# A change to a kernel

A Trainium2 kernel in raw Bass. Each change is traced through the code before it is run; then its result is given, and at the end why.

## The inputs

From the reference program:

~~~python
kernel_name = 'mk_decoder_preln_d2_seqx_r8_b9bcc6'
~~~

The reference program's inputs, by name, type and shape:

~~~text
x: float32 [4, 512, 128]
ctx_1024: float32 [4, 77, 128]
mask_BxS2_bf0: bool [4, 77]
L0_attn_W_qkv: float32 [3, 16, 8, 128]
L0_attn_W_o: float32 [128, 128]
L0_xattn_Wq: float32 [128, 1024]
L0_xattn_Wk: float32 [128, 1024]
L0_xattn_Wv: float32 [128, 1024]
L0_xattn_Wo: float32 [1024, 128]
L0_xattn_ln_g: float32 [128]
L0_xattn_ln_b: float32 [128]
L0_ffn_w_gate: float32 [128, 8]
L0_ffn_w_g: float32 [8, 128, 176]
L0_ffn_w_u: float32 [8, 128, 176]
L0_ffn_w_d: float32 [8, 176, 128]
L1_attn_Wq: float32 [128, 128]
L1_attn_Wkv: float32 [256, 128]
L1_attn_Wproj: float32 [128, 128]
L1_attn_bproj: float32 [128]
L1_xattn_Wk: float32 [128, 128]
L1_xattn_Wv: float32 [128, 128]
L1_xattn_bv: float32 [128]
L1_xattn_Wq: float32 [128, 128]
L1_xattn_bq: float32 [128]
L1_xattn_Wo: float32 [128, 128]
L1_xattn_bo: float32 [128]
L1_ffn_keys: float32 [16, 128]
L1_ffn_w1: float32 [16, 512, 128]
L1_ffn_b1: float32 [16, 512]
L1_ffn_w2: float32 [16, 128, 512]
L1_ffn_b2: float32 [16, 128]
L1_ffn_rw: float32 [16, 128]
L1_ffn_rb: float32 [16]
~~~

## The kernel

This version passes the check below. Parts that the changes do not touch are left out, as marked.

~~~python
from contextlib import ExitStack
import numpy as np
import concourse.bass as bass
from concourse import mybir
F32, BF16, F16 = mybir.dt.float32, mybir.dt.bfloat16, mybir.dt.float16
F32R = mybir.dt.float32r
U8, I32 = mybir.dt.uint8, mybir.dt.int32
BYTES = {F32: 4, F32R: 4, BF16: 2, F16: 2}
ALU = mybir.AluOpType
ACT = mybir.ActivationFunctionType
AX = mybir.AxisListType
P = 128
B, S, D = 4, 512, 128
T = S // P
H = 16
DK = D // H
S2 = 77
DH = 64
VW = 96
E0, M0, K0 = 8, 176, 2
# ... lines 21 to 27 stand in the diff
GRID = 16.0
MAGIC = 1536.0
QLO, QHI = MAGIC - 128.0, MAGIC + 127.0
VHALF = T * H * (P + DK) // 2
VSTRIDE = H * (P + DK)
UNITS = T * H
SLOTS = 2
ROUNDS = B // SLOTS
STAGES = "ABCDEF"
PIECES = {st: {} for st in STAGES}
def _place(stage, step, *piece):
    PIECES[stage].setdefault(step, []).append(piece)
# ... lines 40 to 52 left out
for _n, _p in enumerate("TQKV"):
# ... lines 54 to 63 left out
_place("C", 9, "C", 1, "gateT")
_place("C", 14, "C", 0, "Y")
_place("C", 16, "D", 0, "xq")
_place("C", 17, "D", 0, "T")
_place("C", 18, "D", 0, "Q")
_place("C", 19, "D", 0, "K")
_place("C", 20, "D", 0, "V")
_place("C", 26, "C", 1, "Y")
# ... lines 72 to 98 stand in the diff
    at = 0
    for name, w in widths:
        table[name] = at
        at += w
    return at
CF_COLS = _columns(CF, [("ident", P), ("rope_q", S), ("rope_k", P), ("rope_ks", P), ("kcausal", P),
                        ("headmask", H), ("before", E1 * E1)])
CB_COLS = _columns(CB, [("ident", P), ("causal", P), ("spread0", MT0 * P), ("spread1", E1 * P)])
# ... lines 107 to 126 left out
    put(f, CF, "before", np.tile((e[None, :] < e[:, None]).astype(np.float32).reshape(1, -1), (P, 1)))
# ... lines 128 to 137 left out
def decoder(nc, x, ctx_tok_d, mask_t, const_f, const_b, w_first, w_small, b_wq, b_wk, b_wv, b_wo,
            c_g, c_u, c_d, f_w1, f_w2, out):
    with ExitStack() as stack:
        def sb(name, shape, dt=F32):
            return stack.enter_context(nc.sbuf_tensor(name, shape, dt))
        def sem(name):
            return stack.enter_context(nc.semaphore(name))
        bank = [stack.enter_context(nc.psum_tensor(f"bank{i}", [P, 512], F32)) for i in range(8)]
        cf = sb("cf", [P, CF_COLS])
        ident = cf[:, CF["ident"]:CF["ident"] + P]
# ... lines 148 to 152 left out
        before = cf[:, CF["before"]:CF["before"] + E1 * E1].rearrange("p (e j) -> p e j", e=E1)
# ... lines 154 to 157 left out
        spread1 = cb[:, CB["spread1"]:CB["spread1"] + E1 * P]
# ... lines 159 to 178 left out
        bqE = sb("bqE", [P, P])
        boE = small[:, SW["boE"]:SW["boE"] + D]
        keysF = small[:, SW["keysF"]:SW["keysF"] + E1]
        rwF = small[:, SW["rwF"]:SW["rwF"] + E1]
        rbF = small[:, SW["rbF"]:SW["rbF"] + E1]
# ... lines 184 to 192 stand in the diff
        padbias_r = sb("padbias_r", [P, SLOTS])
        X = sb("X", [P, SLOTS, T, D])
        xnT = sb("xnT", [P, SLOTS, S])
# ... lines 196 to 201 left out
        C = sb("C", [P, SLOTS, D])
        Cn = sb("Cn", [P, SLOTS, D])
        CT = sb("CT", [P, SLOTS, P])
# ... lines 205 to 210 left out
        Vmd = masked_v[:, 0:T * VSTRIDE // 2].bitcast(BF16).rearrange("p (t c) -> p t c", t=T)
# ... lines 212 to 217 left out
        OTn = sb("OTn", [P, 2, P])
        kt1 = sb("kt1", [P, 2, P])
# ... lines 220 to 227 stand in the diff
        rank = sb("rank", [P, T, E1])
        gmax = sb("gmax", [P, T])
# ... lines 230 to 235 left out
        GT = sb("GT", [P, SLOTS, S], BF16)
        xsq = sb("xsq", [P, D])
        x2 = sb("x2", [P, T])
# ... lines 239 to 242 left out
        zq = sb("zq", [P, 2, P], BF16)
        kpT = sb("kpT", [P, SLOTS, P])
# ... lines 245 to 255 stand in the diff
            def at(shape, dt):
                n = int(np.prod(shape[1:])) * BYTES[dt] // 4
                view = region[:, used[0]:used[0] + n]
                used[0] += n
                if dt not in (F32, F32R):
                    view = view.bitcast(dt)
                if len(shape) == 3:
                    view = view.rearrange("p (a b) -> p a b", b=shape[2])
                if len(shape) == 4:
# ... lines 265 to 271 stand in the diff
            xn = sb_over("xn", [P, SLOTS, T, D])
            shared_acf = sb_over("shared_acf", [P, ACF])
            shared_bd = sb_over("shared_bd", [P, BD])
# ... lines 275 to 282 stand in the diff
        at = carver(shared_acf)
        QT = at([P, SLOTS, S], F32)
        KT = at([P, SLOTS, S], F32)
        Vtok = at([P, T, D], F32)
        Pa = at([P, 3, S], F32)
        PTa = at([P, 3, S], F32)
        at = carver(shared_acf)
        sS = at([P, 2, S], F32)
        tS = at([P, 2, S], F32)
        hid0 = at([P, 3, S], F32)
# ... lines 293 to 301 stand in the diff
        th = at([P, 2, S], F32)
        PTb = at([P, 3, S], F32)
        at = carver(shared_bd)
        xh = ph = at([P, S], F16)
        xq = at([P, S], BF16)
        xqT = at([P, S], BF16)
        QTd = at([P, SLOTS, S], BF16)
        KTd = at([P, SLOTS, S], BF16)
        Vq = at([P, SLOTS, T, D], BF16)
        y16 = at([P, 3, S], F16)
        Ed = at([P, 3, S], F32)
        Pb = at([P, 3, S], BF16)
        PTd = at([P, 3, S], BF16)
# ... lines 315 to 338 stand in the diff
        def rounded(j):
            return (rs["d_y16v"], j // 3 + 1) if j % 3 == 2 else (rs["d_y16"], j + 1 - (j + 1) // 3)
        with nc.Block() as block:
            @block.sync
            def _(sp):
                sp.dma_start(cf[:], const_f).then_inc(ld_const, 16)
                sp.dma_start(cb[:], const_b).then_inc(ld_const, 16)
                sp.dma_start(first[:], w_first).then_inc(ld_const, 16)
                sp.dma_start(X[:], x[0]).then_inc(ld_x, 16)
# ... lines 348 to 386 left out
            def _(pe):
# ... lines 388 to 390 left out
            def _(act):
# ... lines 392 to 394 left out
        with nc.Fori(0, ROUNDS) as rnd:
            with nc.Block() as block:
# ... lines 397 to 408 stand in the diff
                        sp.wait_ge(rs["x_done"], s + 1)
                        sp.dma_start(out[rnd * SLOTS + s], X[:, s]).then_inc(rs[f"stored{s}"], 16)
                    for s in range(SLOTS):
                        sp.wait_ge(rs[f"stored{s}"], 16)
                        sp.dma_start(X[:, s], x[rnd + 1, :, s]).then_inc(rs["ld_next"], 16)
                    sp.wait_ge(rs["ld_c"], 16)
                    sp.wait_ge(rs["ld_next"], 16 * SLOTS)
                @block.tensor
                def _(pe):
                    mm, tr = nc.tensor.matmul, nc.tensor.transpose
                    pe.wait_ge(ld_const, 48)
                    pe.wait_ge(ld_small, 2 * 16)
                    def piece(stage, s, name):
# ... lines 422 to 424 left out
                        b7, b7h = bank[7], bf_bank(7)
                        if name == "T":
                            pe.wait_ge(*((rs["xq_ready"], s + 1) if stage == "D" else
                                         (rs["xn_ready"], ln_no(stage, s) + 1)))
                        if name == "ctx":
                            pe.wait_ge(rs["cn_ready"], s + 1)
                        if name in ("V0", "K0"):
# ... lines 432 to 442 stand in the diff
                            pe.wait_ge(rs["piece_free"], n)
                        if name == "T" and stage == "D":
                            for t in range(T):
                                last = tr(b7h[:, t * P:t * P + P], xq[:, t * P:t * P + P], ident_b)
                        elif name == "T":
                            for t in range(T):
                                last = tr(b7[:, t * P:t * P + P], xn[:, s, t, :], ident)
                        elif name in "QK":
                            w, rhs = (wA, xnT[:, s, :]) if stage == "A" else (wD, xqT[:])
                            o = D * (name == "K")
                            last = mm(b7[:], w[:, o:o + D], rhs, start=True, stop=True)
# ... lines 454 to 461 left out
                        elif name in ("V0", "V1"):
                            o = 512 * int(name[1])
                            last = mm(b7[:], CnT[:, s, :], wBv[:, o:o + 512], start=True, stop=True)
                        elif name[0] == "K":
                            for j in range(2):
                                h = 2 * int(name[1:]) + j
                                o = h * 3 * DH
                                mm(b7[:, j * P:j * P + P], wBk[:, o:o + P], CnT[:, s, :], start=True, stop=True)
                                last = mm(b7[:, 256 + j * P:256 + j * P + P], wBk[:, o + DH:o + DH + P], CnT[:, s, :],
                                          start=True, stop=True)
                        elif name == "kv":
                            mm(b7[:, 0:P], wE[:, 0:D], CT[:, s, :], start=True, stop=True)
                            last = mm(b7[:, P:2 * P], wE[:, D:2 * D], CT[:, s, :], start=True, stop=True)
# ... lines 475 to 480 stand in the diff
                                last = mm(b7[:, t * E:t * E + E], xnT[:, s, t * P:t * P + P], w[:], start=True, stop=True)
                        elif name == "gateT":
                            g = Gs0 if stage == "C" else Gs1
                            for t in range(T):
                                last = tr(b7h[:, t * P:t * P + P], g[:, t, :], ident_b)
                        elif name == "Y":
                            y = yT[:] if stage == "C" else acc[:, s, :]
                            for t in range(T):
                                last = tr(b7[:, t * P:t * P + P], y[:, t * P:t * P + P], ident)
                        last.then_inc(rs["piece_full"], 1)
                    def pieces(stage, i):
                        for p in PIECES[stage].get(i, []):
                            piece(*p)
# ... lines 494 to 615 left out
                    for i in range(STEPS["D"]):
# ... lines 617 to 634 left out
                        if 0 <= j < 2 * UNITS:
# ... lines 636 to 644 left out
                            for k in range(T):
                                last = mm(bank[4 + g % 2][:, 0:P], Vmd[:, k, h * P:h * P + P],
                                          PTd[:, j % 3, k * P:k * P + P], start=False,
                                          stop=(h == H - 1 and k == T - 1))
                            last.then_inc(rs["d_pv"], 1)
                        j = i - 11
                        if j >= 0 and j % H == H - 1:
                            g = j // H
                            pe.wait_ge(rs["d_zq"], g + 1)
                            mm(bank[4 + g % 2][:, P:2 * P], zq[:, g % 2, :], wD[:, 3 * D:4 * D], start=True,
# ... lines 655 to 717 stand in the diff
                    av = nc.scalar.activation
                    def piece(stage, s, name):
                        b7, b7h = bank[7], bf_bank(7)
                        n = NTH.get((stage, s, name))
                        full, free = rs["piece_full"], rs["piece_free"]
                        if name == "gate2":
                            act.wait_ge(rs["glog_ready"], 2 * (stage == "F") + s + 1)
                            E = E0 if stage == "C" else E1
# ... lines 726 to 764 left out
                        elif name in ("V0", "V1"):
# ... lines 766 to 769 left out
                            av(Vx[:, o:o + 8, 0:DH], b7[:].rearrange("p (h d) -> p h d", d=DH),
                               ACT.Copy).then_inc(free, 1)
                        elif name == "kv":
                            act.wait_ge(full, n + 1)
                            av(kpT[:, s, :], b7[:, 0:P], ACT.Copy, scale=float(D) ** -0.5)
# ... lines 775 to 782 stand in the diff
                    def pieces(stage, i):
                        for p in PIECES[stage].get(i, []):
                            piece(*p)
                    for p in FIRST:
                        piece(*p)
                    for i in range(STEPS["A"]):
# ... lines 789 to 831 left out
                    for i in range(STEPS["C"]):
                        if i < SLOTS * MT0:
# ... lines 834 to 836 left out
                            av(sS[:, i % 2, :], bank[i % 2][:], ACT.Silu).then_inc(rs["c_silu"], 1)
                        j = i - 2
                        if 0 <= j < SLOTS * MT0 and j % MT0 == MT0 - 1:
# ... lines 840 to 845 stand in the diff
                            if i >= 3:
                                act.wait_ge(rs["d_exp"], i - 2)
                            av(y16[:, i % 3, :], score[i % 3][:], ACT.Copy, bias=MAGIC,
                               scale=DSCALE).then_inc(rs["d_y16"], 1)
                        j = i - 2
                        if 0 <= j < 2 * UNITS:
                            act.wait_ge(rs["d_clip"], j + 1)
                            if j >= 3:
# ... lines 854 to 899 stand in the diff
                    v = nc.vector
                    steps = [0]
                    def chain(ins):
                        steps[0] += 1
                        ins.then_inc(rs["vec_step"], 1)
                        dve.wait_ge(rs["vec_step"], steps[0])
                    def stats(s, tiles, signal):
                        for t in tiles:
                            last = v.bn_stats(st6[:, s, t, :], X[:, s, t, :])
                        chain(last)
                        for t in tiles:
                            last = v.bn_aggr(mv[:, s, t, :], st6[:, s, t, :])
                        if signal:
                            last.then_inc(rs["stats_ready"], 1)
                    def piece(stage, s, name):
# ... lines 915 to 929 left out
                        elif name == "xq":
# ... lines 931 to 935 left out
                            chain(v.tensor_scalar(xh[:], xh[:], QLO, QHI, ALU.max, ALU.min))
                            v.tensor_scalar(xq[:], xh[:], -MAGIC, None, ALU.add).then_inc(rs["xq_ready"], 1)
                            dve.wait_ge(rs["xq_ready"], s + 1)
                        elif stage == "D" and name in "QKV":
                            dve.wait_ge(free, n + 1)
                            chain(v.tensor_scalar(ph[:], ph[:], QLO, QHI, ALU.max, ALU.min))
                            dst = {"Q": QTd[:, s, :], "K": KTd[:, s, :],
# ... lines 943 to 948 stand in the diff
                            if stage == "F":
                                dve.wait_ge(rs["piece_free"], NTH["F", s, "T"] + 1)
                                dve.wait_ge(rs["x2_ready"], (s + 1) * T)
                                v.tensor_tensor(xTl[:, s, :], xnT[:, s, :], xTh[:, s, :], ALU.subtract) \
                                    .then_inc(rs["f_xl"], 1)
                            dve.wait_ge(full, n + 1)
                            if stage == "C":
                                v.tensor_copy(L, b7[:, 0:T * E].rearrange("p (t e) -> p t e", e=E)).then_inc(free, 1)
                            else:
                                for t in range(T):
                                    last = v.scalar_tensor_tensor(L[:, t, :], b7[:, t * E:t * E + E], x2[:, t:t + 1],
# ... lines 960 to 974 left out
                        elif name == "gate2":
                            E, K, G = (E0, K0, Gs0) if stage == "C" else (E1, K1, Gs1)
# ... lines 977 to 991 left out
                        elif name == "Y":
                            dve.wait_ge(full, n + 1)
                            xs = X[:, s].rearrange("p t d -> p (t d)")
                            v.tensor_tensor(xs, xs, b7[:], ALU.add).then_inc(free, 1)
                            dve.wait_ge(free, n + 1)
                            if stage == "C":
                                stats(s, range(T), True)
                            else:
                                v.tensor_copy(orin[:, 0:1], ssum[:, 0, 0:1]).then_inc(rs["x_done"], 1)
# ... lines 1001 to 1006 stand in the diff
                        chain(v.bn_stats(cst6[:, s, :], C[:, s, :]))
                        v.bn_aggr(cmv[:, s, :], cst6[:, s, :]).then_inc(rs["cstats_ready"], 1)
                    for p in FIRST:
                        piece(*p)
                    for i in range(STEPS["A"]):
                        if i in (0, UNITS + 4):
                            s = i // UNITS
                            dve.wait_ge(rs["piece_free"], NTH["A", s, "V"] + 1)
# ... lines 1015 to 1056 left out
                    for i in range(STEPS["B"]):
# ... lines 1058 to 1063 left out
                        if j >= 0 and j % 2 == 1 and j < SLOTS * H:
# ... lines 1065 to 1072 left out
                            for k in range(2):
                                ins = v.tensor_tensor(On[:, 4 * k:4 * k + 4, :], O[k][:, :, 0:DH],
# ... lines 1075 to 1103 left out
                    for i in range(STEPS["D"]):
# ... lines 1105 to 1124 left out
                        if 0 <= j < 2 * UNITS:
                            dve.wait_ge(rs["d_exp"], j + 1)
# ... lines 1127 to 1132 stand in the diff
                            if j >= 3:
                                dve.wait_ge(rs["d_pv"], j - 2)
                            v.tensor_copy(PTd[:, j % 3, :], bf_bank(2 + j % 2)[:, 0:S]).then_inc(rs["d_ptc"], 1)
                        j = i - 9
                        if j >= 0 and j % H == H - 1:
                            g = j // H
                            dve.wait_ge(rs["d_pv"], j + 1)
# ... lines 1140 to 1146 left out
                        if j >= 0 and j % H == H - 1:
# ... lines 1148 to 1150 left out
                            v.scalar_tensor_tensor(X[:, s, t, :], bank[4 + g % 2][:, P:2 * P], GRID ** -2, X[:, s, t, :],
                                                   ALU.mult, ALU.add).then_inc(rs["d_xadd"], 1)
                            dve.wait_ge(rs["d_xadd"], g + 1)
# ... lines 1154 to 1178 stand in the diff
                            dve.wait_ge(rs["f_hi"], j + 1)
                            if j >= 3:
# ... lines 1181 to 1205 stand in the diff
                def _(pool):
                    g = nc.gpsimd
                    steps = [0]
                    def chain(ins):
                        steps[0] += 1
                        ins.then_inc(rs["pool_step"], 1)
                        pool.wait_ge(rs["pool_step"], steps[0])
                    def norm(stage, s):
                        pool.wait_ge(rs["stats_ready"], ln_no(stage, s) + 1)
                        mean, var = mv[:, s, :, 0], mv[:, s, :, 1]
                        chain(g.tensor_scalar(ve[:, s, :], var, 1.0, EPS, ALU.mult, ALU.add))
                        chain(g.tensor_tensor(rstd[:, s, :], ve[:, s, :], neghalf[:], ALU.pow))
                        if stage == "B":
                            chain(g.tensor_tensor(v2[:, s, :], var, rstd[:, s, :], ALU.mult))
                            chain(g.tensor_tensor(v2[:, s, :], v2[:, s, :], rstd[:, s, :], ALU.mult))
                            chain(g.tensor_scalar(v2[:, s, :], v2[:, s, :], 1.0, EPS, ALU.mult, ALU.add))
                            chain(g.tensor_tensor(v2[:, s, :], v2[:, s, :], neghalf[:], ALU.pow))
                            chain(g.tensor_tensor(rstd[:, s, :], rstd[:, s, :], v2[:, s, :], ALU.mult))
                        chain(g.tensor_tensor(nmr[:, s, :], mean, rstd[:, s, :], ALU.mult))
                        chain(g.tensor_scalar(nmr[:, s, :], nmr[:, s, :], -1.0, 0.0, ALU.mult, ALU.add))
                        for t in range(T):
                            last = g.tensor_scalar(xn[:, s, t, :], X[:, s, t, :], rstd[:, s, t:t + 1],
                                                   nmr[:, s, t:t + 1], ALU.mult, ALU.add)
                        last.then_inc(rs["xn_ready"], 1)
# ... lines 1230 to 1267 left out
                    def grid_probs(j):
# ... lines 1269 to 1273 left out
                        g.tensor_scalar(Pb[:, j % 3, :], Ed[:, j % 3, :], drin[:, j % 4:j % 4 + 1], 8.0,
                                        ALU.mult, ALU.add).then_inc(rs["d_p4"], 1)
# ... lines 1276 to 1281 stand in the diff
                        if i >= 4:
                            pool.wait_ge(rs["d_s"], i - 3)
                        g.tensor_scalar(Qmd[:, i % 4, :], QTd[:, s, qt * P:qt * P + P], headmask[:, h:h + 1], 1.0,
                                        ALU.mult, ALU.mult).then_inc(rs["d_qm"], 1)
                        grid_probs(i - 7)
# ... lines 1287 to 1308 stand in the diff
                        g.tensor_scalar(hh[:, i % 3, :], hid1[:, i % 2, :], 1.0, 1.0, ALU.mult,
                                        ALU.mult).then_inc(rs["f_hi"], 1)
# ... lines 1311 to 1359 left out
~~~

## The check

Each version is built for the chip and then run in the instruction-level simulator with its race detector on. The run must end, and the outputs must be finite and agree with the reference within bounds. A version can fail by a data race, a semaphore race, a deadlock, NaN or inf, wrong values, a read of memory that it has not written, or a refusal by the build. The simulator fills memory that was never written with NaN and refuses most reads of bytes that still belong to an earlier tile.

## Change 1, to the kernel above

~~~diff
--- before.py
+++ after.py
@@ -21,7 +21,7 @@
 E1, M1, K1 = 16, 512, 4
 MT0 = E0 * M0 // P
 FT1 = M1 // P
-WRING = 2
+WRING = 3
 EPS = 1e-5
 CAP = 30.0
 NEG = -1e30
@@ -72,27 +72,34 @@
 for _n, _p in enumerate("TQKV"):
     _place("D", 30 + 3 * _n, "D", 1, _p)
 _place("D", 26, "D", 1, "xq")
-_place("D", 100, "E", 0, "T")
-_place("E", 2, "E", 1, "T")
-_place("E", 10, "F", 0, "T")
-_place("E", 10, "F", 0, "x2")
-_place("E", 11, "F", 0, "gate")
-_place("E", 12, "F", 0, "gate2")
-_place("E", 13, "F", 0, "gateT")
-_place("E", 14, "F", 1, "T")
-_place("E", 14, "F", 1, "x2")
-_place("E", 15, "F", 1, "gate")
-_place("E", 16, "F", 1, "gate2")
-_place("E", 17, "F", 1, "gateT")
-_place("F", 130, "F", 0, "Y")
-_place("F", 134, "F", 1, "Y")
+for _i, _p in ((86, "T"), (87, "scores"), (88, "exp"), (89, "probs"), (90, "turn"), (91, "out")):
+    _place("D", _i, "E", 0, _p)
+for _i, _p in ((104, "T"), (104, "x2"), (105, "gate"), (108, "gate2"), (113, "gateT")):
+    _place("D", _i, "F", 0, _p)
+for _i, _p in ((3, "T"), (4, "scores"), (5, "exp"), (6, "probs"), (7, "turn"), (8, "out")):
+    _place("F", _i, "E", 1, _p)
+for _i, _p in ((11, "T"), (11, "x2"), (12, "gate"), (14, "gate2"), (17, "gateT")):
+    _place("F", _i, "F", 1, _p)
+_place("F", 127, "F", 0, "Y")
+_place("F", 135, "F", 1, "Y")
+GROUPS = [(0, 0), (1, 0), (2, 0), (0, 1), (1, 1)]
+for _e in range(3, E1):
+    GROUPS += [(_e, 0), (_e - 1, 1)]
+GROUPS.append((E1 - 1, 1))
+ADDS = [sum(e > 0 for e, _ in GROUPS[:n]) for n in range(len(GROUPS) + 1)]
+SPLIT_0 = (116, 118)
+SPLITS = {2: (5, 6), 3: (19, 20)}
+SPLITS.update({_e: (8 * _e - 9, 8 * _e - 7) for _e in range(4, E1)})
+SPLIT_AT = {i: [(e, k) for e in SPLITS for k in range(2) if SPLITS[e][k] == i] for i in range(8 * E1)}
 STEPS = {"A": 2 * UNITS + 10, "B": SLOTS * H + 8, "C": SLOTS * MT0 + 6, "D": 2 * UNITS + 13,
-         "E": SLOTS * T + 10, "F": SLOTS * E1 * FT1 + 8}
+         "E": 0, "F": SLOTS * E1 * FT1 + 9}
 ORDER = list(FIRST) + [p for st in STAGES for i in range(STEPS[st]) for p in PIECES[st].get(i, [])
-                        if p[2] not in ("gate2", "xq", "x2")]
+                        if p[2] not in ("gate2", "xq", "x2", "exp", "probs")]
 NTH = {p: n for n, p in enumerate(ORDER)}
 assert len(NTH) == len(ORDER)
 def ln_no(stage, s):
+    if stage in "EF":
+        return STAGES.index("E") * SLOTS + s * 2 + (stage == "F")
     return STAGES.index(stage) * SLOTS + s
 CF, CB, FW, SW = {}, {}, {}, {}
 def _columns(table, widths):
@@ -184,9 +191,9 @@
         keysq = sb("keysq", [P, E1])
         wFgate = sb("wFgate", [P, E1])
         cstF = sb("cstF", [P, E1])
-        w1F = sb("w1F", [P, WRING, M1])
+        w1F = sb("w1F", [P, M1])
         b1F = small[:, SW["b1F"]:SW["b1F"] + E1 * FT1]
-        w2F = sb("w2F", [P, WRING, FT1 * D])
+        w2F = sb("w2F", [P, FT1 * D])
         b2F = small[:, SW["b2F"]:SW["b2F"] + E1]
         mask_w = sb("mask_w", [S2, 1], I32)
         padbias = sb("padbias", [P, B])
@@ -220,8 +227,6 @@
         kt2 = sb("kt2", [P, 2, P])
         Vx = sb("Vx", [P, H, VW])
         orin = sb("orin", [P, 8])
-        On = sb("On", [P, 8, DH])
-        OTs = sb("OTs", [P, S])
         Lg = sb("Lg", [P, T, E1])
         cmp1 = sb("cmp1", [P, T, E1, E1], BF16)
         cmp2 = sb("cmp2", [P, T, E1, E1], BF16)
@@ -245,11 +250,10 @@
         vpT = sb("vpT", [P, SLOTS, P])
         kq = sb("kq", [P, SLOTS, P])
         vpo = sb("vpo", [P, SLOTS, P])
-        emax = sb("emax", [P, 4])
-        esum = sb("esum", [P, 4])
-        erin = sb("erin", [P, 4])
-        Pe = sb("Pe", [P, 2, P])
-        PTe = sb("PTe", [P, 2, P])
+        emax = sb("emax", [P, T])
+        esum = sb("esum", [P, T])
+        Pe = sb("Pe", [P, T, P])
+        PTe = sb("PTe", [P, S])
         score = [bank[0], bank[1], bank[6]]
         def carver(region):
             used = [0]
@@ -265,7 +269,7 @@
                     view = view.rearrange("p (a b c) -> p a b c", b=shape[2], c=shape[3])
                 return view
             return at
-        ACF, BD, FA, FB = 5632, 6144, 3072, 5120
+        ACF, BD, FA, FB, FC = 5632, 8192, 4096, 4096, 2048
         with ExitStack() as over:
             def sb_over(name, shape, dt=F32):
                 return over.enter_context(nc.sbuf_tensor(name, shape, dt))
@@ -275,8 +279,9 @@
         xTl = sb("xTl", [P, SLOTS, S], F32R)
         hidden_r = sb("hidden_r", [P, FA], F32R)
         sb("rest_of_acf", [P, ACF - FA])
-        weights_r = sb("weights_r", [P, FB], F32R)
-        sb("rest_of_bd", [P, BD - FB])
+        weights_r12 = sb("weights_r12", [P, FB], F32R)
+        sb("rest_of_bd", [P, BD - FB - FC])
+        weights_r0 = sb("weights_r0", [P, FC], F32R)
         at = carver(shared_acf)
         wDraw = small[:, SW["wDraw"]:SW["wDraw"] + 4 * D]
         wDh = at([P, 4 * D], F16)
@@ -293,9 +298,11 @@
         yT = at([P, S], F32)
         at = carver(shared_acf)
         at([P, FA], F32)
-        GbS = at([P, 2, S], F32)
         ytmp = at([P, S], F32)
         acc = at([P, SLOTS, S], F32)
+        at = carver(shared_acf)
+        On = at([P, 8, DH], F32)
+        OTs = at([P, S], F32)
         at = carver(shared_bd)
         Kst = at([P, H, P], F32)
         qcs = at([P, 2, S], F32)
@@ -315,24 +322,25 @@
         at = carver(shared_bd)
         at([P, FB], F32)
         hid1 = at([P, 2, S], F32)
+        GbS = at([P, 2, S], F32)
         at = carver(hidden_r)
-        hh, hl = at([P, 3, S], F32R), at([P, 3, S], F32R)
-        at = carver(weights_r)
-        w1h, w1l = at([P, WRING, M1], F32R), at([P, WRING, M1], F32R)
-        w2h, w2l = at([P, WRING, FT1 * D], F32R), at([P, WRING, FT1 * D], F32R)
-        xTh = at([P, SLOTS, S], F32R)
+        hh, hl, xTh = at([P, 3, S], F32R), at([P, 3, S], F32R), at([P, SLOTS, S], F32R)
+        split_w = [[at([P, M1], F32R) for _ in range(4)] for at in (carver(weights_r0),)]
+        at = carver(weights_r12)
+        split_w += [[at([P, M1], F32R) for _ in range(4)] for _ in range(2)]
+        w1h, w1l, w2h, w2l = zip(*split_w)
         ld_const, ld_x, ld_small = sem("ld_const"), sem("ld_x"), sem("ld_small")
         c_zeroed = sem("c_zeroed")
         ld_B, ld_C = sem("ld_B"), sem("ld_C")
         prep_dve, prep_act, prep_pool, prep_pe = sem("prep_dve"), sem("prep_act"), sem("prep_pool"), sem("prep_pe")
-        names = """ld_w0 ld_w1 ld_c ld_next stored0 stored1 vec_step pool_step act_step stats_ready cstats_ready xn_ready
+        names = """ld_w1 ld_w2 ld_c ld_next stored0 stored1 vec_step pool_step act_step stats_ready cstats_ready xn_ready
             cn_ready piece_full piece_free k_ready xq_ready dq_ready glog_ready gexp_ready gates_ready
             x2_ready pad_ready x_done v_clean
             a_qm a_vm a_s a_max a_exp a_pT a_ptc a_pv a_rexp a_rT a_rTc a_otn a_out a_xadd
             b_q b_qcs b_s b_tanh b_exp b_causal b_pv b_on b_ot b_otc b_out b_xadd
             c_g c_gub c_silu c_t c_hid c_y c_yc
             d_qm d_vm d_s d_y16 d_y16v d_rin d_clip d_exp d_p4 d_pT d_ptc d_pv d_zq d_out d_xadd
-            e_s e_max e_exp e_pT e_ptc e_pv e_xadd
+            e_kq e_sub e_exp e_p
             f_whi f_wlo f_xl f_hi f_lo f_h f_gelu f_gb f_gbc f_dn f_acc f_sum""".split()
         rs = {n: sem(n) for n in names}
         vdiag = lambda t: t.rearrange("p t (h c) -> p t h c", c=P + DK)[:, :, :, 0:DK]
@@ -397,12 +405,12 @@
                 @block.sync
                 def _(sp):
                     for e in range(E1):
-                        if e >= WRING:
-                            sp.wait_ge(rs["f_wlo"], 4 * (e - WRING + 1))
-                        sp.dma_start(w1F[:, e % WRING, :], f_w1[:, e * M1:e * M1 + M1]) \
-                            .then_inc(rs[f"ld_w{e % WRING}"], 16)
-                        sp.dma_start(w2F[:, e % WRING, :], f_w2[:, e * M1:e * M1 + M1]) \
-                            .then_inc(rs[f"ld_w{e % WRING}"], 16)
+                        if e:
+                            sp.wait_ge(rs["f_wlo"], 2 * e - 1)
+                        sp.dma_start(w1F[:], f_w1[:, e * M1:e * M1 + M1]).then_inc(rs["ld_w1"], 16)
+                        if e:
+                            sp.wait_ge(rs["f_wlo"], 2 * e)
+                        sp.dma_start(w2F[:], f_w2[:, e * M1:e * M1 + M1]).then_inc(rs["ld_w2"], 16)
                     sp.wait_ge(rs["piece_full"], NTH["B", 1, "ctx"] + 1)
                     sp.dma_start(C[0:S2], ctx_tok_d[rnd + 1]).then_inc(rs["ld_c"], 16)
                     for s in range(SLOTS):
@@ -432,11 +440,13 @@
                             pe.wait_ge(ld_B, 4 * 16)
                         if name == "gate" and stage == "C":
                             pe.wait_ge(ld_C, 3 * 16)
+                        if name == "turn":
+                            pe.wait_ge(rs["e_p"], s + 1)
                         if name == "gateT":
                             pe.wait_ge(rs["gates_ready"], 2 * (stage == "F") + s + 1)
                         if name == "Y":
                             pe.wait_ge(*((rs["c_yc"], s + 1) if stage == "C" else
-                                         (rs["f_sum"], SLOTS * (E1 - 2) + s + 1)))
+                                         (rs["f_sum"], ADDS[-3 + 2 * s])))
                         if stage == "D" and name == "Q":
                             pe.wait_ge(prep_dve, 4)
                         if n:
@@ -475,6 +485,18 @@
                         elif name == "fold":
                             mm(b7[:, 0:P], wE[:, 2 * D:3 * D], kpT[:, s, :], start=True, stop=True)
                             last = mm(b7[:, P:2 * P], vpT[:, s, :], wE[:, 3 * D:4 * D], start=True, stop=True)
+                        elif name == "scores":
+                            for t in range(T):
+                                o = t * VW
+                                mm(b7[:, o:o + VW], xnT[:, s, t * P:t * P + P], kq[:, s, 0:VW], start=True, stop=False)
+                                last = mm(b7[:, o:o + VW], bqE[:], kpT[:, s, 0:VW], start=False, stop=True)
+                        elif name == "turn":
+                            for t in range(T):
+                                last = tr(b7[:, t * P:t * P + P], Pe[:, t, :], ident)
+                        elif name == "out":
+                            for t in range(T):
+                                last = mm(b7[:, t * P:t * P + P], PTe[:, t * P:t * P + P], vpo[:, s, :], start=True,
+                                          stop=True)
                         elif name == "gate":
                             w, E = (wCgate, E0) if stage == "C" else (wFgate, E1)
                             for t in range(T):
@@ -655,63 +677,43 @@
                                stop=True).then_inc(rs["d_out"], 1)
                         pieces("D", i)
                     pe.wait_ge(rs["d_xadd"], SLOTS * T)
-                    for i in range(STEPS["E"]):
-                        if i < SLOTS * T:
-                            s, t = i // T, i % T
-                            if t == 0:
-                                pe.wait_ge(rs["piece_free"], NTH["E", s, "T"] + 1)
-                            if i >= 2:
-                                pe.wait_ge(rs["e_exp"], i - 1)
-                            mm(bank[i % 2][:, 0:VW], xnT[:, s, t * P:t * P + P], kq[:, s, 0:VW], start=True, stop=False)
-                            mm(bank[i % 2][:, 0:VW], bqE[:], kpT[:, s, 0:VW], start=False,
-                               stop=True).then_inc(rs["e_s"], 1)
-                        j = i - 1
-                        if 0 <= j < SLOTS * T:
-                            pe.wait_ge(rs["e_exp"], j + 1)
-                            if j >= 2:
-                                pe.wait_ge(rs["e_ptc"], j - 1)
-                            tr(bank[2 + j % 2][:, 0:P], Pe[:, j % 2, :], ident).then_inc(rs["e_pT"], 1)
-                        j = i - 2
-                        if 0 <= j < SLOTS * T:
-                            pe.wait_ge(rs["e_ptc"], j + 1)
-                            if j >= 2:
-                                pe.wait_ge(rs["e_xadd"], j - 1)
-                            mm(bank[4 + j % 2][:, 0:P], PTe[:, j % 2, :], vpo[:, j // T, :], start=True,
-                               stop=True).then_inc(rs["e_pv"], 1)
-                        pieces("E", i)
-                    pe.wait_ge(rs["e_xadd"], SLOTS * T)
                     NF = E1 * SLOTS * FT1
                     for i in range(STEPS["F"]):
                         if i < NF:
-                            e, s, f, g = i // (SLOTS * FT1), i // FT1 % SLOTS, i % FT1, i // FT1
-                            if i % (SLOTS * FT1) == 0:
-                                pe.wait_ge(rs["f_wlo"], 4 * e + 4)
-                            if e == 0 and f == 0:
+                            (e, s), f = GROUPS[i // FT1], i % FT1
+                            if f == 0 and s == 0:
+                                pe.wait_ge(rs["f_wlo"], 2 * e + 1)
+                            if f == 0 and e == 0:
                                 pe.wait_ge(rs["f_xl"], s + 1)
-                            if e == 0 and f == 0:
-                                pe.wait_ge(rs["piece_free"], NTH["F", s, "gateT"] + 1)
                             if i >= 3:
                                 pe.wait_ge(rs["f_gelu"], i - 2)
-                            wh, wl = w1h[:, e % WRING, f * P:f * P + P], w1l[:, e % WRING, f * P:f * P + P]
+                            wh, wl = w1h[e % WRING][:, f * P:f * P + P], w1l[e % WRING][:, f * P:f * P + P]
                             mm(score[i % 3][:], wh, xTh[:, s, :], start=True, stop=False)
                             mm(score[i % 3][:], wh, xTl[:, s, :], start=False, stop=False)
                             mm(score[i % 3][:], wl, xTh[:, s, :], start=False, stop=True).then_inc(rs["f_h"], 1)
-                            if f == 0:
-                                if g >= 2:
-                                    pe.wait_ge(rs["f_gbc"], g - 1)
-                                mm(bank[4 + g % 2][:], spread1[:, e * P:e * P + P], GT[:, s, :],
-                                   start=True, stop=True).then_inc(rs["f_gb"], 1)
                         j = i - 3
                         if 0 <= j < NF:
-                            e, f, g = j // (SLOTS * FT1), j % FT1, j // FT1
+                            (e, s), f, g = GROUPS[j // FT1], j % FT1, j // FT1
+                            if f == 0 and s == 0:
+                                pe.wait_ge(rs["f_wlo"], 2 * e + 2)
                             pe.wait_ge(rs["f_lo"], j + 1)
                             if f == 0 and g >= 2:
                                 pe.wait_ge(rs["f_acc"], g - 1)
-                            wh, wl = w2h[:, e % WRING, f * P:f * P + P], w2l[:, e % WRING, f * P:f * P + P]
+                            wh, wl = w2h[e % WRING][:, f * P:f * P + P], w2l[e % WRING][:, f * P:f * P + P]
                             mm(bank[2 + g % 2][:], wh, hh[:, j % 3, :], start=(f == 0), stop=False)
                             mm(bank[2 + g % 2][:], wh, hl[:, j % 3, :], start=False, stop=False)
                             mm(bank[2 + g % 2][:], wl, hh[:, j % 3, :], start=False,
                                stop=(f == FT1 - 1)).then_inc(rs["f_dn"], 1)
+                        j = i - 6
+                        if 0 <= j < NF and j % FT1 == 0:
+                            g = j // FT1
+                            e, s = GROUPS[g]
+                            if e == 0:
+                                pe.wait_ge(rs["piece_free"], NTH["F", s, "gateT"] + 1)
+                            if g >= 2:
+                                pe.wait_ge(rs["f_gbc"], g - 1)
+                            mm(bank[4 + g % 2][:], spread1[:, e * P:e * P + P], GT[:, s, :],
+                               start=True, stop=True).then_inc(rs["f_gb"], 1)
                         pieces("F", i)
                 @block.scalar
                 def _(act):
@@ -775,8 +777,13 @@
                             av(vpT[:, s, :], b7[:, P:2 * P], ACT.Identity, bias=bE[:, 0:1]).then_inc(free, 1)
                         elif name == "fold":
                             act.wait_ge(full, n + 1)
-                            av(kq[:, s, :], b7[:, 0:P], ACT.Copy)
-                            av(vpo[:, s, :], b7[:, P:2 * P], ACT.Copy).then_inc(free, 1)
+                            av(kq[:, s, :], b7[:, 0:P], ACT.Copy).then_inc(rs["e_kq"], 1)
+                        elif name == "exp":
+                            act.wait_ge(rs["e_sub"], s + 1)
+                            av(Pe[:, :, 0:S2], Pe[:, :, 0:S2], ACT.Exp).then_inc(rs["e_exp"], 1)
+                        elif name == "turn":
+                            act.wait_ge(full, n + 1)
+                            av(PTe[:], b7[:], ACT.Copy).then_inc(free, 1)
                         elif name == "gateT":
                             act.wait_ge(full, n + 1)
                             av(GT[:, s, :], b7h[:, 0:S], ACT.Copy).then_inc(free, 1)
@@ -840,6 +847,11 @@
                             act.wait_ge(rs["c_y"], j + 1)
                             av(yT[:], bank[6][:], ACT.Copy).then_inc(rs["c_yc"], 1)
                         pieces("C", i)
+                    def split_weight(e, k):
+                        act.wait_ge(rs[f"ld_w{k + 1}"], 16 * (e + 1))
+                        if e >= WRING:
+                            act.wait_ge(rs["f_dn"], (GROUPS.index((e - WRING, 1)) + 1) * FT1)
+                        av((w1h, w2h)[k][e % WRING], (w1F, w2F)[k][:], ACT.Copy).then_inc(rs["f_whi"], 1)
                     for i in range(STEPS["D"]):
                         if i < 2 * UNITS and i % 3 < 2:
                             act.wait_ge(rs["d_s"], i + 1)
@@ -854,46 +866,29 @@
                                 act.wait_ge(rs["d_p4"], j - 2)
                             av(Ed[:, j % 3, :], y16[:, j % 3, :], ACT.Exp, bias=-MAGIC / GRID, scale=1.0 / GRID,
                                accum_out=dsum[:, j % 4:j % 4 + 1]).then_inc(rs["d_exp"], 1)
+                        if i in SPLIT_0:
+                            split_weight(0, SPLIT_0.index(i))
                         pieces("D", i)
-                    def split_weights(e, parts):
-                        act.wait_ge(rs[f"ld_w{e % WRING}"], 32 * (e // WRING + 1))
-                        if e >= WRING:
-                            act.wait_ge(rs["f_dn"], (e - WRING + 1) * SLOTS * FT1)
-                        for k in parts:
-                            up, full = ((w1h, w1F), (w2h, w2F))[k]
-                            av(up[:, e % WRING, :], full[:, e % WRING, :], ACT.Copy).then_inc(rs["f_whi"], 1)
                     act.wait_ge(rs["d_xadd"], SLOTS * T)
-                    for i in range(STEPS["E"]):
-                        if i in (3, 5):
-                            split_weights(i // 2 - 1, (0, 1))
-                        if i < SLOTS * T:
-                            act.wait_ge(rs["e_max"], i + 1)
-                            if i >= 2:
-                                act.wait_ge(rs["e_pT"], i - 1)
-                            av(Pe[:, i % 2, 0:S2], bank[i % 2][:, 0:S2], ACT.Exp, bias=emax[:, i % 4:i % 4 + 1],
-                               accum_out=esum[:, i % 4:i % 4 + 1]).then_inc(rs["e_exp"], 1)
-                        j = i - 1
-                        if 0 <= j < SLOTS * T:
-                            act.wait_ge(rs["e_pT"], j + 1)
-                            if j >= 2:
-                                act.wait_ge(rs["e_pv"], j - 1)
-                            av(PTe[:, j % 2, :], bank[2 + j % 2][:, 0:P], ACT.Copy).then_inc(rs["e_ptc"], 1)
-                        pieces("E", i)
+                    split_weight(1, 0)
+                    split_weight(1, 1)
                     for i in range(STEPS["F"]):
                         if i < SLOTS * E1 * FT1:
-                            u = i // (SLOTS * FT1) * FT1 + i % FT1
+                            e, f = GROUPS[i // FT1][0], i % FT1
                             act.wait_ge(rs["f_h"], i + 1)
                             if i >= 2:
                                 act.wait_ge(rs["f_lo"], i - 1)
-                            av(hid1[:, i % 2, :], score[i % 3][:], ACT.Gelu, bias=b1F[:, u:u + 1]).then_inc(rs["f_gelu"], 1)
-                            if i % (SLOTS * FT1) in (2, 4) and SLOTS * FT1 < i < (E1 - 1) * SLOTS * FT1:
-                                split_weights(i // (SLOTS * FT1) + 1, (i % (SLOTS * FT1) // 2 - 1,))
-                            if i % FT1 == 1:
-                                q = i // FT1
-                                act.wait_ge(rs["f_gb"], q + 1)
-                                if q >= 2:
-                                    act.wait_ge(rs["f_acc"], q - 1)
-                                av(GbS[:, q % 2, :], bank[4 + q % 2][:], ACT.Copy).then_inc(rs["f_gbc"], 1)
+                            av(hid1[:, i % 2, :], score[i % 3][:], ACT.Gelu, bias=b1F[:, e * FT1 + f:e * FT1 + f + 1]) \
+                                .then_inc(rs["f_gelu"], 1)
+                        for e, k in SPLIT_AT.get(i, []):
+                            split_weight(e, k)
+                        j = i - 7
+                        if 0 <= j < SLOTS * E1 * FT1 and j % FT1 == 0:
+                            q = j // FT1
+                            act.wait_ge(rs["f_gb"], q + 1)
+                            if q >= 2:
+                                act.wait_ge(rs["f_acc"], q - 1)
+                            av(GbS[:, q % 2, :], bank[4 + q % 2][:], ACT.Copy).then_inc(rs["f_gbc"], 1)
                         pieces("F", i)
                 @block.vector
                 def _(dve):
@@ -943,6 +938,30 @@
                                    "V": Vq[:, s].rearrange("p t d -> p (t d)")}[name]
                             v.tensor_scalar(dst, ph[:], -MAGIC, None, ALU.add).then_inc(rs["dq_ready"], 1)
                             dve.wait_ge(rs["dq_ready"], 3 * s + "QKV".index(name) + 1)
+                        elif name == "fold":
+                            dve.wait_ge(rs["e_kq"], s + 1)
+                            v.tensor_tensor(vpo[:, s, :], b7[:, P:2 * P], boE[:], ALU.add).then_inc(free, 1)
+                        elif name == "scores":
+                            sc = b7[:, 0:T * VW].rearrange("p (t c) -> p t c", c=VW)[:, :, 0:S2]
+                            dve.wait_ge(full, n + 1)
+                            chain(v.tensor_reduce(emax[:], sc, AX.X, ALU.max))
+                            v.tensor_tensor(Pe[:, :, 0:S2], sc, emax[:].unsqueeze(2).broadcast_to([P, T, S2]),
+                                            ALU.subtract).then_inc(rs["e_sub"], 1)
+                            dve.wait_ge(rs["e_sub"], s + 1)
+                            v.tensor_copy(orin[:, 0:1], emax[:, 0:1]).then_inc(free, 1)
+                        elif name == "probs":
+                            pr = Pe[:, :, 0:S2]
+                            dve.wait_ge(rs["e_exp"], s + 1)
+                            chain(v.tensor_reduce(esum[:], pr, AX.X, ALU.add))
+                            chain(v.reciprocal(esum[:], esum[:]))
+                            v.tensor_tensor(pr, pr, esum[:].unsqueeze(2).broadcast_to([P, T, S2]),
+                                            ALU.mult).then_inc(rs["e_p"], 1)
+                        elif name == "out":
+                            dve.wait_ge(full, n + 1)
+                            xs = X[:, s].rearrange("p t d -> p (t d)")
+                            v.tensor_tensor(xs, xs, b7[:], ALU.add).then_inc(free, 1)
+                            dve.wait_ge(free, n + 1)
+                            stats(s, range(T), True)
                         elif name == "gate":
                             E = E0 if stage == "C" else E1
                             L = Lg[:, :, 0:E]
@@ -1001,6 +1020,10 @@
                     def pieces(stage, i):
                         for p in PIECES[stage].get(i, []):
                             piece(*p)
+                    def split_weight(e, k):
+                        dve.wait_ge(rs["f_whi"], 2 * e + k + 1)
+                        v.tensor_tensor((w1l, w2l)[k][e % WRING], (w1F, w2F)[k][:], (w1h, w2h)[k][e % WRING],
+                                        ALU.subtract).then_inc(rs["f_wlo"], 1)
                     v.tensor_copy(padbias_r[:], padbias[:, bass.ds(rnd * SLOTS, SLOTS)]).then_inc(rs["pad_ready"], 1)
                     for s in range(SLOTS):
                         stats(s, range(T), True)
@@ -1127,6 +1150,8 @@
                             if j >= 4:
                                 dve.wait_ge(rs["d_p4"], j - 3)
                             v.reciprocal(drin[:, j % 4:j % 4 + 1], dsum[:, j % 4:j % 4 + 1]).then_inc(rs["d_rin"], 1)
+                        if i in SPLIT_0:
+                            split_weight(0, SPLIT_0.index(i))
                         j = i - 6
                         if 0 <= j < 2 * UNITS:
                             dve.wait_ge(rs["d_pT"], j + 1)
@@ -1154,25 +1179,8 @@
                             chain(v.tensor_tensor(X[:, s, t, :], X[:, s, t, :], bpD[:], ALU.add))
                             stats(s, [t], t == T - 1)
                         pieces("D", i)
-                    for i in range(STEPS["E"]):
-                        if i < SLOTS * T:
-                            dve.wait_ge(rs["e_s"], i + 1)
-                            if i >= 4:
-                                dve.wait_ge(rs["e_exp"], i - 3)
-                            v.tensor_reduce(emax[:, i % 4:i % 4 + 1], bank[i % 2][:, 0:S2], AX.X, ALU.max,
-                                            negate=True).then_inc(rs["e_max"], 1)
-                        j = i - 2
-                        if 0 <= j < SLOTS * T:
-                            s, t = j // T, j % T
-                            dve.wait_ge(rs["e_exp"], j + 1)
-                            chain(v.reciprocal(erin[:, j % 4:j % 4 + 1], esum[:, j % 4:j % 4 + 1]))
-                            dve.wait_ge(rs["e_pv"], j + 1)
-                            v.scalar_tensor_tensor(X[:, s, t, :], bank[4 + j % 2][:, 0:P], erin[:, j % 4:j % 4 + 1],
-                                                   X[:, s, t, :], ALU.mult, ALU.add).then_inc(rs["e_xadd"], 1)
-                            dve.wait_ge(rs["e_xadd"], j + 1)
-                            chain(v.tensor_tensor(X[:, s, t, :], X[:, s, t, :], boE[:], ALU.add))
-                            stats(s, [t], t == T - 1)
-                        pieces("E", i)
+                    split_weight(1, 0)
+                    split_weight(1, 1)
                     for i in range(STEPS["F"]):
                         j = i - 1
                         if 0 <= j < SLOTS * E1 * FT1:
@@ -1181,25 +1189,25 @@
                                 dve.wait_ge(rs["f_dn"], j - 2)
                             v.tensor_tensor(hl[:, j % 3, :], hid1[:, j % 2, :], hh[:, j % 3, :], ALU.subtract) \
                                 .then_inc(rs["f_lo"], 1)
-                        j = i - 4
-                        if 0 <= j < SLOTS * E1 * FT1 and j % FT1 == FT1 - 1:
+                        for e, k in SPLIT_AT.get(i, []):
+                            split_weight(e, k)
+                        j = i - 8
+                        if 0 <= j < SLOTS * E1 * FT1 and j % FT1 == 0:
                             q = j // FT1
-                            e, s = q // SLOTS, q % SLOTS
-                            dve.wait_ge(rs["f_dn"], j + 1)
+                            e, s = GROUPS[q]
+                            dve.wait_ge(rs["f_dn"], (q + 1) * FT1)
                             dve.wait_ge(rs["f_gbc"], q + 1)
                             dst = ytmp[:] if e else acc[:, s, :]
-                            if q > SLOTS:
-                                dve.wait_ge(rs["f_sum"], q - SLOTS)
+                            if ADDS[q]:
+                                dve.wait_ge(rs["f_sum"], ADDS[q])
                             v.scalar_tensor_tensor(dst, bank[2 + q % 2][:], b2F[:, e:e + 1], GbS[:, q % 2, :],
                                                    ALU.add, ALU.mult).then_inc(rs["f_acc"], 1)
-                        j = i - 5
-                        if 0 <= j < SLOTS * E1 * FT1 and j % FT1 == FT1 - 1:
+                        j = i - 9
+                        if 0 <= j < SLOTS * E1 * FT1 and j % FT1 == 0:
                             q = j // FT1
-                            e, s = q // SLOTS, q % SLOTS
+                            e, s = GROUPS[q]
                             if e:
                                 dve.wait_ge(rs["f_acc"], q + 1)
-                                if q > SLOTS:
-                                    dve.wait_ge(rs["f_sum"], q - SLOTS)
                                 v.tensor_tensor(acc[:, s, :], acc[:, s, :], ytmp[:], ALU.add).then_inc(rs["f_sum"], 1)
                         pieces("F", i)
                 @block.gpsimd
@@ -1276,6 +1284,8 @@
                     for i in range(2 * UNITS):
                         if i == UNITS + 16:
                             norm("E", 0)
+                        if i == UNITS + 34:
+                            norm("F", 0)
                         s, qt, h = i // UNITS, i // H % T, i % H
                         if i % UNITS == 0:
                             pool.wait_ge(rs["dq_ready"], 3 * s + 1)
@@ -1287,22 +1297,12 @@
                     for j in range(2 * UNITS - 7, 2 * UNITS):
                         grid_probs(j)
                     norm("E", 1)
-                    pool.wait_ge(rs["d_pv"], 2 * UNITS)
-                    g.memset(vdiag(Vmd), 0.0)
-                    def split_weights(e, quarters):
-                        for k in quarters:
-                            low, full, up = ((w1l, w1F, w1h), (w2l, w2F, w2h))[k // 2]
-                            half = slice(k % 2 * M1 // 2, (k % 2 + 1) * M1 // 2)
-                            pool.wait_ge(rs["f_whi"], 2 * e + k // 2 + 1)
-                            g.tensor_tensor(low[:, e % WRING, half], full[:, e % WRING, half], up[:, e % WRING, half],
-                                            ALU.subtract).then_inc(rs["f_wlo"], 1)
-                    norm("F", 0)
-                    split_weights(0, range(4))
-                    norm("F", 1)
-                    split_weights(1, range(4))
                     for i in range(SLOTS * E1 * FT1):
-                        if i % (SLOTS * FT1) >= 4 and SLOTS * FT1 < i < (E1 - 1) * SLOTS * FT1:
-                            split_weights(i // (SLOTS * FT1) + 1, (i % FT1,))
+                        if i == 2:
+                            pool.wait_ge(rs["d_pv"], 2 * UNITS)
+                            g.memset(vdiag(Vmd), 0.0)
+                        if i == 9:
+                            norm("F", 1)
                         pool.wait_ge(rs["f_gelu"], i + 1)
                         if i >= 3:
                             pool.wait_ge(rs["f_dn"], i - 2)
~~~

### Trace

1. The hunks in order.
   - `WRING` goes from 2 to 3.
   - Stage E becomes pieces on bank 7 inside D and F. F follows `GROUPS`; `ADDS`, `SPLITS`, `STEPS`, `ORDER` and `ln_no` change.
   - `w1F`/`w2F` become single buffers. `On`, `OTs` and `erin` go; `Pe`, `PTe`, `emax` and `esum` are reshaped.
   - BD=8192, FA=4096, FB=4096, FC=2048. `weights_r12` and `weights_r0` replace `weights_r`; `On`, `OTs`, `GbS` and `xTh` move.
   - Semaphores: `ld_w0` and six `e_*` go; `ld_w2`, `e_kq`, `e_sub` and `e_p` come.
   - SP reloads weights on `f_wlo`. PE gets scores/turn/out, the group order and a late `f_gb`.
   - ACT gets fold/exp/turn and `split_weight`; DVE gets fold/scores/probs/out, the weight low parts and new accumulate offsets.
   - Pool loses the splits; `norm("F", s)` and the memset move.

2. Aliases in BD. D carves 256+256+256, then 3×512, 768, 1536, 768, 768 = 6144 words. `weights_r12` is words 0-4095, `rest_of_bd` 4096-6143, `weights_r0` 6144-8191. Does `split_weight(0, k)` at D steps 116 and 118 hit live D data? Slot 0 sits past word 6144. B's carve (2048+1024+1024+1536 = 5632) ends below it too. No overlap.

3. Slot 1 (words 0-2047) covers `xq`, `xqT`, `QTd`, `KTd`. ACT writes it only after `act.wait_ge(rs["d_xadd"], SLOTS * T)`, which follows the last `d_out`, hence all D reads by PE, and Pool's through `d_qm` and `d_p4`. DVE writes `w1l[1]` after `f_whi`. `hid1` (4096-5119) and `GbS` (5120-6143) cover `Ed`, `Pb`, `PTd`; ACT writes both after that same wait.

4. Aliases in ACF. `hh`+`hl`+`xTh` = 1536+1536+1024 = 4096, exactly FA; `ytmp` and `acc` end at 5632. `xTh[:, 0]` (3072-3583) covers part of `hid0`, `xTh[:, 1]` covers `yT`. The first is written by piece T at D 104 behind `piece_full`, and PE has completed all C matmuls by then, since matmuls complete in program order. `On`/`OTs` (0-1023) cover A's `QT` and C's `sS`. B's first `On` write follows a PE product issued after A's score matmuls; C's first `sS` write follows a PE product issued after B's last read of `OTs`. Both close through PE order.

5. `xTl` has the address of `xn`, slot for slot. In gate F, `dve.wait_ge(rs["piece_free"], NTH["F", s, "T"] + 1)` and the `x2_ready` wait stand before the `xTl` write. Pool's later `norm("E", 1)` and `norm("F", 1)` write slot 1 only, and `xTl[:, 1]` is written after both.

6. LayerNorm numbering. `ln_no` gives E0=8, F0=9, E1=10, F1=11. DVE signals: D slot 0 end (about step 75), E0 out (D 91), D slot 1 end, E1 out (F 8). Pool calls E0 at i=80, F0 at 98, E1 after the loop, F1 at i=9. The orders agree. Could Pool at 98 starve PE before step 91? Pool has issued `d_qm` through i=97 and `grid_probs(90)`, more than PE needs through step 91. No cycle.

7. E pieces. Scores: four 96-column outputs end at column 384 of one bank. Each `start=True` clears bits for the whole bank, as the Trainium skill's PSUM page states, but each pair finishes before the next starts, so finished data stays. DVE reduces, subtracts with one PSUM input, waits `e_sub`, and only then frees the bank by a copy into `orin`. ACT exponentiates in place; DVE sums and scales; PE waits `e_p`. Columns 77-127 of `Pe` must be zero: that fill stands in lines left out. Probabilities now sum to one before the product, so adding `boE` into each row of `vpo` equals adding it to the output.

8. Fold. ACT waits full, writes `kq`, raises `e_kq`; DVE then reads the other half of bank 7 and raises `free` once. The accesses are serial. `boE` needs its load: PE waited `ld_small` 32 before the fold, and the chain reaches DVE. PE's scores wait `piece_free`, which covers `kq` as well. The early return of PE for names outside `ORDER` (now exp and probs) is in left-out lines.

9. Group order: (0,0) (1,0) (2,0) (0,1) (1,1) (3,0) (2,1) ... (15,0)=29, (14,1)=30, (15,1)=31; 32 in all. Ring reuse: e=3 waits f_dn 16, made at PE step 18, split at 19; e=4 waits 20, PE step 22, split at 23; general e waits 8e-12, PE step 8e-10, split 8e-9. First use is step 8e-4 for w1 and 8e-1 for w2, against 8e-9 and 8e-7. For e=3, PE step 20 needs f_wlo 7 from DVE step 19, which needs f_hi 19, f_dn 16 and ACT's split after gelu 19 (f_h 20, PE step 19). No cycle.

10. Weight loads. `w1F` for e waits f_wlo 2e-1, the end of split (e-1, 0); `w2F` waits 2e. DVE reads after ACT, so both readers are done. Each load semaphore has one transfer in flight, so 16(e+1) is exact.

11. Early F. Pool stops at i=9 for stats 12, from E1 out at DVE step 8. PE step 8 needs f_wlo 5 (DVE step 5), f_lo 6 and gelu 6; DVE step 8 needs f_hi 8, f_dn 4 and f_gbc 1 (ACT step 7, after f_gb 1 at PE step 6). Pool has already given f_hi 9. PE step 11 needs f_lo 9, hence f_hi 9: given. PE step 12 waits f_xl 2, which DVE raises before waiting for the gate matmul issued later at step 12. It holds.

12. Accumulation. Group q: `f_acc` at DVE step 4q+8, sum at 4q+9. `ADDS[q]` counts only sums already issued, so `ytmp` and `acc` are ordered. PE reuses bank 2+g%2 after f_acc g-1; `GbS` likewise. `gateT` for F1 is at 17, used at 18. The end: Y0 at 127 waits `ADDS[30]`=28, raised at step 125; Y1 at 135 waits 30, raised at 133. Last step is 136.

13. Space: BD +8 KiB, `Pe` and `PTe` +2 KiB, against -8 KiB for `w1F`, `w2F`, `On` and `OTs`: about +2 KiB. The total cannot be formed from the printed lines.

14. Weighing: no fault found. The riskiest new access is ACT's write of a reused weight slot under PE's late reads, closed by `act.wait_ge(rs["f_dn"], (GROUPS.index((e - WRING, 1)) + 1) * FT1)`. Residual risk lies in the unseen zero fill of `Pe`, the unseen dispatch of the new names, and space. The forecast is a pass.

Verdict before the run: it passes the check (chance of passing: 80 in 100).

### Result

The version passed the check.

## Why change 1 passed

A near version deadlocked:

~~~text
DeadlockException: Deadlock detected!
simulate(): machine quiescent with 16 timeline(s) still parked — deadlock:
  core 0 I-10378: parked on SemWait { wait: SyncWait { sync_type: semaphore, id: 175, ant_name: Some("d_exp"), wait_mode: sem_ge_imm, wait_value: Some(95), wait_reg: None }, receive_overhead_ns: 11 }
  core 0 I-12415: parked on SemWait { wait: SyncWait { sync_type: semaphore, id: 119, ant_name: Some("stats_ready"), wait_mode: sem_ge_imm, wait_value: Some(11), wait_reg: None }, receive_overhead_ns: 35 }
[cut]
~~~

From that version to this one:

~~~diff
--- before.py
+++ after.py
@@ -99,4 +99,6 @@
 assert len(NTH) == len(ORDER)
 def ln_no(stage, s):
+    if stage in "EF":
+        return STAGES.index("E") * SLOTS + s * 2 + (stage == "F")
     return STAGES.index(stage) * SLOTS + s
 CF, CB, FW, SW = {}, {}, {}, {}
~~~

The place easiest to break is the LayerNorm numbering. DVE now signals `stats_ready` in the order E0, F0, E1, F1, because slot 0's "out" piece runs at D step 91, before D slot 1 ends. `return STAGES.index("E") * SLOTS + s * 2 + (stage == "F")` gives 8, 9, 10, 11, so `norm("F", 0)` at i=98 waits for 10.

Without those two lines F0 gets 10 and E1 gets 9. Pool then waits for `stats_ready` 11, as the message shows. The eleventh signal is the one at the end of D slot 1. Pool, at i=98, has issued `d_qm` only through i=97 and `grid_probs(90)`, so `d_p4` stops at 91. ACT's exponential j=94 needs `act.wait_ge(rs["d_p4"], j - 2)`, which is 92. `d_exp` therefore stops at 94, matching the printed wait for 95, likely DVE's `dve.wait_ge(rs["d_exp"], j + 1)`. D slot 1 cannot end, and the cycle closes.

The deciding rule comes from the code: no signal that a threshold on a counting semaphore waits for may depend on what the waiting engine still owes. The message confirms it.

On a chip. No chip run of this version is shown, and a pass in the simulator leaves that open.

The trace in hindsight. The forecast was right. Step 6 decided it: E0=8, F0=9, E1=10, F1=11 against the order of DVE's signals, and no starvation at Pool's i=98. Step 14 named ring reuse as riskiest; the near version broke at step 6's place instead.

Step 11 is incomplete in "DVE step 8 needs f_hi 8, f_dn 4": 4 is the wait of the accumulate for group 0, but in the same step the `hl` write has j=7 and its `dve.wait_ge(rs["f_dn"], j - 2)` asks for 5. PE step 7 supplies it, so the conclusion stands.

Step 6's "about step 75" and step 7's zero fill rest on left-out lines, as does step 8's dispatch of new names. The pass settles, for the build and the simulator, the doubts over the fill, the dispatch and the space.

To carry over. When a change interleaves stages that share one counting semaphore, list the producer's signals in issue order and compare each consumer's threshold with that list, including what the waiting engine still owes before the signal can come.
